# A change to a kernel

A Trainium2 kernel in raw Bass. Each change is traced through the code before it is run; then its result is given, and at the end why.

## The inputs

From the reference program:

~~~python
kernel_name = 'mk_decoder_preln_d1_seqx_r4_8a4c88'
~~~

The reference program's inputs, by name, type and shape:

~~~text
x: float32 [4, 1024, 256]
ctx_1024: float32 [4, 154, 256]
L0_attn_W_in: float32 [256, 1024]
L0_attn_conv_w: float32 [512, 4]
L0_attn_conv_b: float32 [512]
L0_attn_W_x: float32 [512, 32]
L0_attn_W_dt: float32 [512, 512]
L0_attn_b_dt: float32 [512]
L0_attn_A_log: float32 [512, 16]
L0_attn_D: float32 [512]
L0_attn_W_out: float32 [512, 256]
L0_xattn_hW: float32 [256, 256]
L0_xattn_hb: float32 [256]
L0_xattn_cW: float32 [256, 256]
L0_xattn_cb: float32 [256]
L0_xattn_qW: float32 [256, 256]
L0_xattn_qb: float32 [256]
L0_xattn_kW: float32 [256, 256]
L0_xattn_kb: float32 [256]
L0_xattn_vW: float32 [256, 256]
L0_xattn_vb: float32 [256]
L0_xattn_oW: float32 [256, 256]
L0_xattn_ob: float32 [256]
L0_ffn_norm_weight: float32 [256]
L0_ffn_gate_weight: bfloat16 [8, 256]
L0_ffn_gate_bias: bfloat16 [8]
L0_ffn_mlp1_weight: bfloat16 [8, 512, 256]
L0_ffn_mlp1_bias: bfloat16 [8, 512]
L0_ffn_mlp2_weight: bfloat16 [8, 256, 256]
L0_ffn_mlp2_bias: bfloat16 [8, 256]
~~~

## The kernel

This version passes the check below. Parts that the changes do not touch are left out, as marked.

~~~python
from contextlib import ExitStack
import concourse.bass as bass
from concourse import mybir
F32 = mybir.dt.float32
BF16 = mybir.dt.bfloat16
U32 = mybir.dt.uint32
ACT = mybir.ActivationFunctionType
ALU = mybir.AluOpType
AX_X = mybir.AxisListType.X
P = 128
HALF = 512
EPS = 1e-5
# ... lines 13 to 15 left out
def decoder_layer(nc, t, out):
    B, S, D = t["x"].shape
    DI = t["W_dt"].shape[0]
    N = t["A_log"].shape[1]
    KTAPS = t["conv_w"].shape[1]
    PAD = KTAPS - 1
    E = t["gate_wT"].shape[1]
    I = t["mlp2_wT"].shape[1]
    LK = t["ctxT"].shape[1] // B
    DK, CT, TT = D // P, DI // P, S // P
    NH = S // HALF
    TH = TT // NH
    KEYS = LK // 2
# ... lines 29 to 36 left out
    zd = nc.dram_tensor("z_rows", (P, CT * S), F32, kind="Internal").ap().rearrange("p (d t) -> p d t", d=CT)
# ... lines 38 to 40 left out
    with ExitStack() as ctx:
        def sb(name, shape, dt=F32):
            return ctx.enter_context(nc.sbuf_tensor(name, shape, dt))
        def sem(name):
            return ctx.enter_context(nc.semaphore(name))
# ... lines 46 to 84 left out
        mix = sb("mix", [P, TH * D], BF16)
# ... lines 86 to 103 left out
        soft = work[:, 0:CT * NH * HALF].rearrange("p (r t) -> p r t", r=CT * NH)
# ... lines 105 to 170 left out
        ps = ctx.enter_context(nc.psum_tensor("ps", [P, 8, HALF], F32))
        HT_BANKS = 2
        GATE_BANK, LINEAR_BANK = 4, 5
        EVICTED = 2
        SUMMED = TT - EVICTED
        def decay_in(d, alone, opening=False):
# ... lines 177 to 213 left out
        mm_ready = sem("mm_ready")
        act_freed = sem("act_freed")
        dve_freed = sem("dve_freed")
# ... lines 217 to 223 left out
        exp_ready = sem("exp_ready")
        dbu_ready = sem("dbu_ready")
        scan_done = sem("scan_done")
        hT_ready = sem("hT_ready")
        hT_used = sem("hT_used")
# ... lines 229 to 235 left out
        both_u = sem("both_u")
        both_a = sem("both_a")
        p1_ready = sem("p1_ready")
# ... lines 239 to 248 left out
        out_ready = sem("out_ready")
        gate_tanh = sem("gate_tanh")
        z_ready = sem("z_ready")
        z_kept = sem("z_kept")
        z_stored = sem("z_stored")
        z_loaded = [sem("z_loaded0"), sem("z_loaded1")]
# ... lines 255 to 264 left out
        mix_added = sem("mix_added")
        halves = range(NH)
        def x_jobs(tiles):
            return [("X", d, c) for d in tiles for c in halves]
        steps = [("S", d, c) for d in range(CT) for c in halves]
        LAST_STEP = CT * NH - 1
        def tiles_of(kind, c):
            if kind in ("O", "Q", "V"):
                return [(kind, c * TH + a, 0) for a in range(TH)]
            return [(kind, k, c) for k in range(CT if kind == "Y" else DK)]
        def both(kind):
            return tiles_of(kind, 0) + tiles_of(kind, 1)
        head = both("Y") + both("O")
        tail = ([("B", 0, 0), ("C", 0, 0)] + steps[0:2] + tiles_of("N", 0) + steps[2:3] +
                tiles_of("N", 1) + steps[3:4] + [("G", 0, 0)] + steps[4:6] + [("CT", 0, c) for c in halves] + steps[6:])
        all_jobs = (head + both("T") + x_jobs((0, 1)) + both("T2") + x_jobs((2, 3)) + both("Q") + both("PT") +
# ... lines 281 to 289 stand in the diff
        act_late = both("PT") + [("B", 0, 0)] + both("N") + [("CT", 0, c) for c in halves]
        act_order = both("T") + x_jobs((0, 1)) + both("T2") + x_jobs((2, 3)) + act_late
        act_alone = both("T2") + act_late
        dve_order = (both("Y") + both("O") +
                     both("Q") + both("V") + [("C", 0, 0)] + steps[0:2] + [("G", 0, 0)] + steps[2:])
        class Phase:
            def __init__(self, c_row, a_row, with_c, with_a, before):
# ... lines 297 to 303 stand in the diff
                return [len(self.jobs), len(self.taken[0]), len(self.taken[1])]
            def bank(self, job):
                return ps[:, self.banks[self.jobs.index(job)], :]
            def wait_mm(self, eng, job):
                eng.wait_ge(mm_ready, self.before[0] + self.jobs.index(job) + 1)
            def wait_taken(self, eng, job):
                by_dve = job in self.taken[1]
                eng.wait_ge(dve_freed if by_dve else act_freed,
                            self.before[1 + by_dve] + self.taken[by_dve].index(job) + 1)
            def wait_bank(self, eng, job):
                i = self.jobs.index(job)
                same = [n for n in range(i) if self.banks[n] == self.banks[i]]
                if same:
                    self.wait_taken(eng, self.jobs[same[-1]])
            def wait_all_taken(self, eng):
                for by_dve, freed in enumerate((act_freed, dve_freed)):
                    if self.taken[by_dve]:
                        self.wait_taken(eng, self.taken[by_dve][-1])
        total_a = Phase(None, 0, False, True, [0, 0, 0]).total()
        total_both = Phase(0, 1, True, True, [0, 0, 0]).total()
        def phase_between(b):
            if isinstance(b, int) and b == 0:
                return Phase(None, 0, False, True, [0, 0, 0])
            before = [n + (b - 1) * m for n, m in zip(total_a, total_both)]
            if isinstance(b, int):
                return Phase(b - 1, None, True, False, before)
            return Phase(b - 1, b, True, True, before)
        def phase_after(b):
            return Phase(b, b + 1, True, True, [n + b * m for n, m in zip(total_a, total_both)])
        def wait_apart(eng, sem, value):
            eng.wait_ge(sem, value)
            eng.sem_inc(passed, 1)
# ... lines 336 to 342 left out
        KCH = ALLK // 2
# ... lines 344 to 349 left out
        def state(b, hf, it, par):
            return b * N + hf * (N // 2) + it * 2 + par
        ITS = N // 4
        DBU_CREDIT, SCAN_CREDIT, HT_CREDIT, HT_READY_CREDIT = 8, 4, HT_BANKS, 16
        EX_CREDIT = 2
        HALF_CREDIT = 2
# ... lines 356 to 368 left out
        Z_CREDIT = 16
        def z_job(b, hf, it):
            return b * TT + hf * ITS + it
# ... lines 372 to 381 left out
        def _(sp):
# ... lines 383 to 413 left out
            def phases(ph):
# ... lines 415 to 422 left out
                if r is not None and b is not None:
                    ph.wait_mm(sp, ("Y", CT - 1, NH - 1))
                    sp.sem_inc(passed, 1)
                    load_x(b, xn_a, x_in)
                if r is not None:
                    ph.wait_taken(sp, ("Y", CT - 1, NH - 1))
                    sp.dma_start(key_bias.rearrange("p (o f) -> p o f", o=1),
                                 k_rowd[bass.ds(r, 1), :].partition_broadcast(P)).then_inc(key_bias_loaded, 16)
                if r is not None:
                    ph.wait_taken(sp, ("V", TT - 1, 0))
                    sp.dma_start(x2d[bass.ds(r * S, S), :].rearrange("(a p) d -> p a d", p=P),
                                 xt[:, :, :]).then_inc(x2_stored, 16)
                if b is not None:
                    ph.wait_taken(sp, ("B", 0, 0))
                    for q in range(QUARTERS):
                        sp.dma_start(bd[bass.ds(b * N, N), q * QUARTER:(q + 1) * QUARTER],
                                     bc_sb[q * 2 * N:q * 2 * N + N, :]).then_inc(b_stored, 16)
# ... lines 440 to 445 left out
                if r is not None:
                    ph.wait_taken(sp, ("CT", 0, NH - 1))
                    sp.dma_start(combd[bass.ds(r * E, E), :], rows[32:32 + E, :]).then_inc(comb_stored, 16)
                    wait_apart(sp, comb_stored, r * 16 + 16)
            def loop(b, bp):
                def load_res(hf):
                    wait_apart(sp, out_stored, (bp * 2 + hf) * 16 + STORE_CREDIT)
                    sp.dma_start(res[:, :, :],
                                 x2d[bass.ds(bp * S + hf * HALF, HALF), :].rearrange("(a p) d -> p a d", p=P)
                                 ).then_inc(res_loaded, 16)
                def store_out(hf):
                    wait_apart(sp, out_ready, bp * 2 + hf + 1)
                    sp.dma_start(out_rows[bass.ds(bp * S + hf * HALF, HALF), :].rearrange("(a p) d -> p a d", p=P),
# ... lines 459 to 461 left out
                def store_z(hf, it):
                    wait_apart(sp, z_kept, z_job(b, hf, it) + 1)
                    sp.dma_start(zd[:, :, bass.ds(it * P + hf * HALF, P)], z_kept_in[bp is not None]
                                 ).then_inc(z_stored, 16)
# ... lines 466 to 485 stand in the diff
                                             combd[bass.ds(bp * E + it * 2 + par, 1),
                                                   hf * HALF:(hf + 1) * HALF].partition_broadcast(P)
# ... lines 488 to 494 stand in the diff
                if bp is not None:
                    load_res(1)
                loads(1, ITS - 1, ITS)
# ... lines 498 to 504 stand in the diff
                    sp.dma_start(kqd[0:(B - 1) * P, :].rearrange("(b p) f -> p b f", p=P),
                                 flat_res[:, 0:(B - 1) * DK * LK].rearrange("p (b f) -> p b f", b=B - 1)
                                 ).then_inc(fold_stored, 16)
                    sp.dma_start(kqd[(B - 1) * P:B * P, :], kq_all[B - 1]).then_inc(fold_stored, 16)
# ... lines 509 to 511 left out
                    sp.dma_start(k_rowd.rearrange("b (o f) -> o b f", o=1),
                                 k_row.rearrange("o (b f) -> o b f", b=B)).then_inc(fold_stored, 16)
# ... lines 514 to 516 left out
            sp.wait_ge(out_stored, B * 2 * 16 + STORE_CREDIT)
        @block.gpsimd
        def _(pool):
            pool.sem_inc(dbu_ready, DBU_CREDIT)
            pool.sem_inc(aw_ready, EX_CREDIT)
            pool.sem_inc(evict_added, EVICTED)
# ... lines 523 to 534 left out
            def norm_scale(n, row, c):
                tiles = slice(c * TH, (c + 1) * TH)
# ... lines 537 to 539 left out
            def phases(ph):
# ... lines 541 to 548 left out
                if b is not None:
                    ph.wait_mm(pool, ("T2" if r is not None else "T", DK - 1, NH - 1))
# ... lines 551 to 556 left out
                if b is not None:
                    pool.wait_ge(b_loaded[0], b * (2 * ITS) * 16 + 16)
                    for i, job in enumerate(steps):
                        _, d, c = job
                        cols = slice(c * HALF, (c + 1) * HALF)
                        if i < LAST_STEP:
                            ph.wait_taken(pool, job)
                            pool.tensor_tensor(dtu[:, d, cols], dt[:, d, cols], xc[:, d, cols],
                                               ALU.mult).then_inc(dtu_ready[0], 1)
# ... lines 566 to 570 left out
            def state_product(w, par, d):
                pool.wait_ge(hT_ready, (w - 1) * TT + HT_READY_CREDIT)
                pool.tensor_tensor(slot(par, d), dtu[:, d, :], b_bcs[par], ALU.mult).then_inc(dbu_ready, 1)
            def loop(b, bp):
                def weigh(hf, it, par):
                    ex_a = gated_a[1 - par]
                    pool.wait_ge(wbc_loaded[1 - par], (bp * 2 * ITS + hf * ITS + it) * 16 + 16 * par)
                    pool.wait_ge(both_a, state(bp, hf, it, par) * 2 + HALF_CREDIT)
                    pool.tensor_tensor(ex_a, ex_a, wbc[:, 1 - par:2 - par, :].broadcast_to([P, 2, HALF]),
                                       ALU.mult).then_inc(aw_ready, 1)
                def add_evicted(hf, it, par):
                    for e in range(EVICTED):
                        pool.wait_ge(evict_ready, (state(b, hf, it, par) - 1) * EVICTED + e + 1)
                        pool.tensor_tensor(stage[:, e, :], stage[:, e, :], evicted[:, e, :],
                                           ALU.add).then_inc(evict_added, 1)
                def body(hf, it, par, first):
                    if hf == 0 and first:
                        return
                    w = state(b, hf, it, par)
                    pool.wait_ge(b_loaded[par], (b * 2 * ITS + hf * ITS + it) * 16 + 16)
                    for d in range(CT):
                        state_product(w, par, d)
                    add_evicted(hf, it, par)
                    if bp is not None:
                        weigh(hf, it, par)
                if b is None:
# ... lines 597 to 605 stand in the diff
                        ph.wait_taken(pool, ("Y", d, c))
                        cols = slice(c * HALF, (c + 1) * HALF)
                        pool.tensor_tensor(xc[:, d, cols], xc[:, d, cols], dt[:, d, cols],
                                           ALU.mult).then_inc(gated[0], 1)
            over_rows(pool, phases, loop)
        @block.scalar
        def _(act):
            act.sem_inc(g_ready, 1)
            act.sem_inc(l_ready, 1)
            act.sem_inc(z_stored, Z_CREDIT)
# ... lines 616 to 627 left out
            def scale_weights():
# ... lines 629 to 631 left out
                act.activation(a_neg[:, :], a_neg[:, :], ACT.Copy, scale=-1.0).then_inc(act_scaled, 1)
                act.activation(w_out[:, :, :], w_out[:, :, :], ACT.Copy, scale=0.5).then_inc(act_scaled, 1)
            def keep_folded(first, last_one):
                act.wait_ge(w_fold, (FOLD_LOADS + 1) * 16)
                for i in range(first, min(last_one, len(fold_jobs))):
# ... lines 637 to 640 left out
                    if what == "WQH":
                        act.activation(wqh[:, k, :], bank[:, 0:D], ACT.Copy)
                        last = act.activation(bq[:, k, :], bank[:, D:D + 1], ACT.Identity, bias=fbias[:, 0, k:k + 1])
                    elif what in "ckv":
                        dst = cT[:, k, keys] if what == "c" else kT[k][:, keys]
                        last = act.activation(dst, bank[:, 0:KCH], ACT.Identity,
                                              bias=fbias[:, 1 + "ckv".index(what), k:k + 1])
                    elif what == "KQ":
                        for i in range(B // 2):
                            last = act.activation(kq_all[c * (B // 2) + i][:, k * LK:(k + 1) * LK],
                                                  bank[:, i * LK:(i + 1) * LK], ACT.Copy)
                    elif what == "KROW":
                        last = act.activation(k_row[:, keys], bank[0:1, 0:KCH], ACT.Copy)
                    elif what == "WQO":
                        last = act.activation(w_qo[:, k, :], bank[:, 0:D], ACT.Copy)
                    elif what == "OROW":
                        last = act.activation(o_row[0:1, :], bank[0:1, 0:D], ACT.Copy)
                    else:
                        last = act.activation(vo_all[k // 4][:, k % 4 * D:(k % 4 + 1) * D], bank[0:KEYS, 0:D], ACT.Copy)
                    last.then_inc(fold_kept, 1)
            def phases(ph):
# ... lines 662 to 684 left out
                    for _, k, _ in tiles_of("N", c):
# ... lines 686 to 694 left out
                def score_exps(c):
                    act.wait_ge(negm_ready, r * NH + c + 1)
                    for job in tiles_of("Q", c):
                        a = job[1]
                        act.activation(probs[:, a, :], probs[:, a, :], ACT.Exp,
                                       scale=float(D) ** -0.5, bias=negm[:, a:a + 1], accum_out=rsum[:, a:a + 1]
# ... lines 701 to 720 left out
                        for job in tiles_of("PT", c):
# ... lines 722 to 775 left out
            def decay(b, alone, hf, it, par, d, opening=False, back=1):
                wait_apart(act, scan_done, state(b, hf, it, par) * CT + (d + 1 - (2 if alone or opening else back))
                           + SCAN_CREDIT)
                act.activation(decay_in(d, alone, opening), dt[:, d, :], ACT.Exp,
                               scale=a_neg[:, bass.ds(it * 2 + (d * N + hf * (N // 2) + par), 1)]
                               ).then_inc(exp_ready, 1)
            def loop(b, bp):
# ... lines 783 to 785 left out
                def evict(hf, it, par):
                    w = state(b, hf, it, par) - 1
                    n = it * 2 + (hf * (N // 2) + par - 1)
                    wait_apart(act, evict_added, w * EVICTED + EVICTED)
                    for e in range(EVICTED):
                        wait_apart(act, hT_ready, w * TT + (e + 1 + HT_READY_CREDIT))
                        act.activation(evicted[:, e, :], ps[:, e % HT_BANKS, :], ACT.Copy,
                                       scale=c_tok[:, e, bass.ds(n, 1)]).then_inc(evict_ready, 1)
                def gate_chain(hf, it, par, j):
                    s = state(bp, hf, it, par)
                    bank = ps[:, GATE_BANK, :]
                    def relu():
                        wait_apart(act, p1_ready, s * 4 + (j * 2 + 1))
                        act.activation(bank, bank, ACT.Relu, scale=-1.0,
                                       bias=bias1[:, bass.ds(it * 8 + (par * 4 + j), 1)]).then_inc(both_gate, 1)
                    def tanh_neg():
                        wait_apart(act, both_gate, s * 2 + (j + 1))
                        act.activation(gate_t[:, j, :], bank, ACT.Tanh, scale=-ALPHA / 2, bias=shift[:, 1:2]
                                       ).then_inc(both_tanh, 1)
                        wait_apart(act, both_tanh, s * 2 + (j + 1))
                        act.activation(bank, bank, ACT.Identity, bias=shift[:, 0:1]).then_inc(both_neg, 1)
                    return relu, tanh_neg
# ... lines 808 to 828 stand in the diff
                    bank = ps[:, LINEAR_BANK, :]
                    wait_apart(act, p1_ready, state(bp, hf, it, par) * 4 + (j * 2 + 2))
                    act.activation(bank, bank, ACT.Relu, scale=-1.0,
                                   bias=bias1[:, bass.ds(it * 8 + (par * 4 + 2 + j), 1)]).then_inc(both_linear, 1)
                def clip(n):
                    bank = ps[:, LINEAR_BANK, :]
                    wait_apart(act, both_linear, n)
                    act.activation(bank, bank, ACT.Relu, scale=-1.0, bias=shift[:, 2:3]).then_inc(both_clipped, 1)
                def body(hf, it, par, first):
                    n = state(0, hf, it, par)
# ... lines 839 to 841 left out
                    if hf == 0 and first:
# ... lines 843 to 850 left out
                            linear_in(hf, it, par, 1)
                        else:
                            keep_folded(n * FOLD_STEP, (n + 1) * FOLD_STEP)
# ... lines 854 to 861 stand in the diff
                    decay(b, bp is None, hf, it, par, 1)
                    if bp is not None:
                        for part in chains[0]:
# ... lines 865 to 871 left out
                        chains[1][0]()
                    decay(b, bp is None, hf, it, par, 3)
                    if bp is None:
# ... lines 875 to 881 stand in the diff
                def expert_only(hf, it, par):
                    ex_g, ex_t, ex_l, _ = ex_sets[par]
                    s = state(bp, hf, it, par)
                    n = state(0, hf, it, par)
                    col = it * 8 + par * 4
                    for j in range(2):
                        if j == 0:
                            wait_apart(act, u_ready, n - 1 + EX_CREDIT)
                        wait_apart(act, p1_ready, s * 4 + (j * 2 + 1))
                        act.activation(ex_g[:, j, :], ps[:, GATE_BANK, :], ACT.Relu, scale=-1.0,
                                       bias=bias1[:, bass.ds(col + j, 1)]).then_inc(g_ready, 1)
                        if j == 0:
                            wait_apart(act, a_ready, n - 1 + EX_CREDIT)
                        wait_apart(act, p1_ready, s * 4 + (j * 2 + 2))
                        act.activation(ex_l[:, j, :], ps[:, LINEAR_BANK, :], ACT.Relu, scale=-1.0,
                                       bias=bias1[:, bass.ds(col + (2 + j), 1)]).then_inc(l_ready, 1)
                    wait_apart(act, g_ready, n * 2 + 3)
                    act.activation(ex_t, ex_g, ACT.Tanh, scale=-ALPHA / 2, bias=shift[:, 1:2]
                                   ).then_inc(t_ready, 1)
                if b is None:
                    with act.Fori(0, 2) as hf:
                        for it in range(ITS):
                            for par in range(2):
                                expert_only(hf, it, par)
                    return
                if bp is None:
# ... lines 908 to 919 stand in the diff
                                  res[:, :, :]).then_inc(out_stored, 16)
            over_rows(act, phases, loop)
        @block.vector
        def _(dve):
            links = {"a": 0, "c": 0}
            LINKS_A, LINKS_C = 4, 19
            def link(ph, kind, ins):
                row, per_row = (ph.a_row, LINKS_A) if kind == "a" else (ph.c_row, LINKS_C)
                n = links[kind] % per_row + 1
                links[kind] += 1
                ins.then_inc(chain[kind], 1)
                wait_apart(dve, chain[kind], row * per_row + n)
            dve.sem_inc(scan_done, SCAN_CREDIT)
            dve.sem_inc(hT_used, HT_CREDIT)
            dve.sem_inc(a_ready, EX_CREDIT)
            dve.sem_inc(u_ready, EX_CREDIT)
            dve.sem_inc(both_u, HALF_CREDIT)
            dve.sem_inc(both_a, HALF_CREDIT)
            dve.sem_inc(mix_taken, 1)
            def norm_stats(ph, n, src, c):
                kind, row = ("a", ph.a_row) if n == 0 else ("c", ph.c_row)
                tiles = range(c * TH, (c + 1) * TH)
# ... lines 942 to 951 left out
            def norm_apply(ph, n, src, dst, done, c):
                dve.wait_ge(rstd_ready[n], (ph.a_row if n == 0 else ph.c_row) * NH + c + 1)
                for a in range(c * TH, (c + 1) * TH):
                    dve.tensor_scalar(dst[:, a, :], src[:, a, :], mv[:, a, 0:1], rstd[:, a:a + 1],
                                      ALU.subtract, ALU.mult).then_inc(done, 1)
            def phases(ph):
                r, b = ph.c_row, ph.a_row
                def convolve(d):
# ... lines 960 to 964 left out
                    dve.tensor_scalar(v, xp[:, d % 2, 0:S], conv_w[:, d, 0:1], chan[:, 0, d:d + 1],
                                      ALU.mult, ALU.add).then_inc(conv_done, 1)
# ... lines 967 to 979 left out
                def step(i):
                    _, d, c = steps[i]
# ... lines 982 to 992 left out
                def score_max(c):
                    tiles = slice(c * TH, (c + 1) * TH)
                    dve.wait_ge(key_bias_loaded, r * 16 + 16)
                    for job in tiles_of("Q", c):
# ... lines 997 to 1001 left out
                    ph.wait_taken(dve, tiles_of("Q", c)[-1])
                    dve.tensor_scalar(negm[:, tiles], mx[:, tiles], -(float(D) ** -0.5), None, ALU.mult
                                      ).then_inc(negm_ready, 1)
                def mean_square(c):
                    tiles = slice(c * TH, (c + 1) * TH)
# ... lines 1007 to 1040 left out
                if r is not None:
                    for c in halves if b is not None else (1,):
                        score_max(c)
                    for c in halves:
                        tiles = slice(c * TH, (c + 1) * TH)
# ... lines 1046 to 1094 left out
                if b is not None:
# ... lines 1096 to 1108 left out
                    _, d, c = steps[LAST_STEP]
                    cols = slice(c * HALF, (c + 1) * HALF)
# ... lines 1111 to 1116 left out
            def scan(w, par, d, decays):
                dve.wait_ge(exp_ready, w * CT + d + 1)
                dve.wait_ge(dbu_ready, w * CT + d + 1 + DBU_CREDIT)
                h = slot(par, d)
                dve.tensor_tensor_scan(h, decays, h, 0.0, ALU.mult, ALU.add).then_inc(scan_done, 1)
            def route(ph):
                r = ph.c_row
                ph.wait_mm(dve, ("G", 0, 0))
                dve.tensor_tensor(lg16[:, :, :], ph.bank(("G", 0, 0))[:, 0:TT * E].rearrange("p (a e) -> p a e", e=E),
                                  gate_b[:, :, :].broadcast_to([P, TT, E]), ALU.add).then_inc(dve_freed, 1)
# ... lines 1127 to 1149 left out
                dve.tensor_tensor(comb[:, :, :], eq[:, 0, :, :], eq[:, 1, :, :], ALU.add).then_inc(comb_ready, 1)
            def loop(b, bp):
                def accumulate(hf, it, par, a):
                    w = state(b, hf, it, par) - 1
                    n = it * 2 + (hf * (N // 2) + par - 1)
                    dve.wait_ge(hT_ready, w * TT + (a + 1 + HT_READY_CREDIT))
                    dve.scalar_tensor_tensor(stage[:, a, :], ps[:, a % HT_BANKS, :], c_tok[:, a, bass.ds(n, 1)],
                                             stage[:, a, :], ALU.mult, ALU.add).then_inc(hT_used, 1)
                def finalize(hf, part):
                    flat16 = xc16[:, hf * TH:(hf + 1) * TH, :].rearrange("p a d -> p (a d)")
                    flat = res[:, :, :].rearrange("p a d -> p (a d)")
                    first_half, last_half = slice(0, HALF), slice(HALF, 2 * HALF)
                    if part == 0:
# ... lines 1163 to 1194 stand in the diff
                                          ALU.mult).then_inc(gated[1], 1)
                def gate_product(s, j):
                    wait_apart(dve, both_neg, s * 2 + j + 1)
                    dve.scalar_tensor_tensor(gate_t[:, j, :], gate_t[:, j, :], 1.0, ps[:, GATE_BANK, :],
                                             ALU.add, ALU.mult).then_inc(both_u, 1)
                def linear_product(s, par, j):
                    wait_apart(dve, both_clipped, s * 2 + j + 1)
                    wait_apart(dve, both_u, s * 2 + j + 1 + HALF_CREDIT)
                    if j == 0:
                        wait_apart(dve, p2_ready, s - 1 + EX_CREDIT)
                    dve.scalar_tensor_tensor(gated_a[par][:, j, :], ps[:, LINEAR_BANK, :], 1.0 - LIMIT,
                                             gate_t[:, j, :], ALU.add, ALU.mult).then_inc(both_a, 1)
# ... lines 1207 to 1243 left out
                def expert_only(hf, it, par, first):
# ... lines 1245 to 1254 left out
                    dve.tensor_scalar(ex_l, ex_l, 2 * LIMIT, -1.0, ALU.min, ALU.mult).then_inc(lin_ready, 1)
                    wait_apart(dve, neg_ready, n + 1)
                    dve.scalar_tensor_tensor(ex_t, ex_t, 1.0, ex_g, ALU.add, ALU.mult).then_inc(u_ready, 1)
# ... lines 1258 to 1260 left out
                    dve.scalar_tensor_tensor(ex_a, ex_l, 1.0 + LIMIT, ex_t, ALU.add, ALU.mult
                                             ).then_inc(a_ready, 1)
                    dve.wait_ge(wbc_loaded[par], (bp * 2 * ITS + hf * ITS + it) * 16 + 16)
                    dve.wait_ge(a_ready, n + 1 + EX_CREDIT)
                    dve.tensor_tensor(ex_a, ex_a, wbc[:, par:par + 1, :].broadcast_to([P, 2, HALF]),
                                      ALU.mult).then_inc(aw_ready, 1)
                    if second:
                        for part in range(2, 5):
                            finalize(0, part)
                if b is None:
# ... lines 1271 to 1287 stand in the diff
            over_rows(dve, phases, loop)
            assert links == {"a": LINKS_A * 2, "c": LINKS_C * 2}
        @block.tensor
        def _(pe):
            pe.sem_inc(p2_ready, EX_CREDIT)
            pe.sem_inc(hT_ready, HT_READY_CREDIT)
            def fold(first, last_one):
                if first == 0:
                    pe.wait_ge(w_fold, (FOLD_LOADS + 1) * 16)
                    phase_between(0).wait_taken(pe, steps[-1])
                for i in range(first, min(last_one, len(fold_jobs))):
                    what, k, c = fold_jobs[i]
                    bank = ps[:, FOLD_BANKS[i % 2], :]
                    cols = slice(k * P, (k + 1) * P)
# ... lines 1302 to 1326 left out
            def transposes(ph, job, src, idn):
                _, k, c = job
                ph.wait_bank(pe, job)
                for a in range(TH):
                    mm = pe.transpose(ph.bank(job)[:, a * P:(a + 1) * P], src[:, c * TH + a, k * P:(k + 1) * P],
                                      idn[:, :])
                mm.then_inc(mm_ready, 1)
            def phases(ph):
                r, b = ph.c_row, ph.a_row
                if r is None:
                    pe.wait_ge(consts, 6)
                for job in ph.jobs:
                    if job[0] == "Y":
                        continue
# ... lines 1341 to 1350 stand in the diff
                ph.wait_bank(pe, job)
                if a == 0:
                    pe.wait_ge(act_scaled, 3)
                if a == 2:
                    pe.wait_ge(mix_taken, r * 2 + 1)
                pe.wait_ge(w_out_loaded, r * 16 + 16)
                for count in gated:
                    pe.wait_ge(count, r * CT + (a // TH + 1) * (CT // 2))
                product(ph.bank(job)[:, 0:D], [(xc[:, d, a * P:(a + 1) * P], w_out[:, d, :])
                                               for d in range(CT)]).then_inc(mm_ready, 1)
            def job_t(ph, r, b, job):
                pe.wait_ge(xn_a_ready, b * TT + (job[2] + 1) * TH)
                transposes(ph, job, xn_a, ident)
            def job_x(ph, r, b, job):
                _, d, c = job
# ... lines 1366 to 1368 left out
                ph.wait_taken(pe, ("T", DK - 1, c))
                product(ph.bank(job), [(w_in[:, k, d * P:(d + 1) * P], xnT[:, k, c * HALF:(c + 1) * HALF])
                                       for k in range(DK)]).then_inc(mm_ready, 1)
            def job_t2(ph, r, b, job):
                pe.wait_ge(xn_c_ready, r * TT + (job[2] + 1) * TH)
                transposes(ph, job, xn_c, ident)
            def job_q(ph, r, b, job):
# ... lines 1376 to 1378 left out
                ph.wait_taken(pe, ("T2", DK - 1, a // TH))
                dst = ph.bank(job)[:, 0:LK]
                product(dst, [(xcT[:, k, a * P:(a + 1) * P], kq[:, k, :]) for k in range(DK)]).then_inc(mm_ready, 1)
            def job_pt(ph, r, b, job):
                _, k, c = job
                pe.wait_ge(probs_ready, r * TT + (c + 1) * TH)
# ... lines 1385 to 1389 left out
            def job_v(ph, r, b, job):
                a = job[1]
                ph.wait_bank(pe, job)
                ph.wait_taken(pe, ("PT", 1, a // TH))
# ... lines 1394 to 1417 left out
            def job_s(ph, r, b, job):
                _, d, c = job
# ... lines 1420 to 1422 left out
            def job_n(ph, r, b, job):
                _, k, c = job
# ... lines 1425 to 1460 left out
            def loop(b, bp):
                if bp is not None:
                    pe.wait_ge(dve_scaled, 5)
                def transpose_states(w, par, tiles):
                    pe.wait_ge(scan_done, w * CT + CT + SCAN_CREDIT)
                    for a in tiles:
                        if EVICTED <= a < 2 * EVICTED:
                            pe.wait_ge(evict_ready, w * EVICTED + (a - EVICTED + 1))
                        else:
                            pe.wait_ge(hT_used, w * SUMMED + (a + 1 if a < EVICTED else a - EVICTED + 1))
                        for d in range(CT):
                            mm = pe.transpose(ps[:, a % HT_BANKS, d * P:(d + 1) * P],
                                              slot(par, d)[:, a * P:(a + 1) * P], ident[:, :])
                        mm.then_inc(hT_ready, 1)
# ... lines 1475 to 1500 left out
                def up(hf, it, par, j, g):
                    taken = both_a if g else both_u
                    pe.wait_ge(taken, state(bp, hf, it, par) * 2 + (j + HALF_CREDIT))
# ... lines 1504 to 1510 left out
                def z_product(hf, it, par):
                    pe.wait_ge(hT_used, state(b, hf, it, par) * SUMMED + 1)
# ... lines 1513 to 1517 left out
                def body(hf, it, par, first):
                    n = state(0, hf, it, par)
                    def transposes_of(tiles):
                        transpose_states(state(b, hf, it, par) - 1, 1 - par, tiles)
                    if hf == 0 and first:
                        if bp is not None:
                            pe.wait_ge(scan_done, state(b, hf, it, par) * CT + (2 + SCAN_CREDIT))
                            up(hf, it, par, 0, 0)
                            up(hf, it, par, 0, 1)
                            phase_between(b).wait_taken(pe, ("CT", 0, NH - 1))
                            phase_between(b).wait_taken(pe, steps[5])
                            bias_product(hf)
# ... lines 1530 to 1536 stand in the diff
                        if hf == 0 and isinstance(it, int):
                            up(0, 0, 0, 1, 0)
                            up(0, 0, 0, 1, 1)
# ... lines 1540 to 1550 left out
                    if bp is None:
                        fold(n * FOLD_STEP + 1, (n + 1) * FOLD_STEP)
                    if bp is not None:
                        up(hf, it, par, 1, 0)
# ... lines 1555 to 1561 stand in the diff
                def expert_only(hf, it, par, first):
                    if not (hf == 0 and first):
                        up_products(hf, it, par, 0)
                    down(hf, it, par, (0,))
                    up_products(hf, it, par, 1)
                    if hf == 0 and first:
                        bias_product(hf)
                    down(hf, it, par, (1,))
                    if hf == 1 and isinstance(it, int) and par == 1:
                        bias_product(hf)
                if b is None:
                    turns(pe, expert_only)
                else:
                    if bp is None:
                        turns_apart(body)
# ... lines 1577 to 1595 stand in the diff
    import numpy as np
    from concourse.bass_utils import run_bass_kernel_spmd
    v = {name: np.asarray(a) for name, a in inputs.items()}
    attn, cross, ffn = "L0_attn_", "L0_xattn_", "L0_ffn_"
    E, I2, D = v[ffn + "mlp1_weight"].shape
    w1 = v[ffn + "mlp1_weight"].reshape(E, I2 // 2, 2, D).transpose(0, 3, 2, 1).reshape(E, D, I2)
    b1 = v[ffn + "mlp1_bias"].reshape(E, I2 // 256, 128, 2).transpose(2, 0, 3, 1).reshape(128, E * I2 // 128)
# ... lines 1603 to 1623 left out
~~~

## The check

Each version is built for the chip and then run in the instruction-level simulator with its race detector on. The run must end, and the outputs must be finite and agree with the reference within bounds. A version can fail by a data race, a semaphore race, a deadlock, NaN or inf, wrong values, a read of memory that it has not written, or a refusal by the build. The simulator fills memory that was never written with NaN and refuses most reads of bytes that still belong to an earlier tile. The race detector takes semaphore waits and drains, with what follows from them, as order. Queue order serves between TensorE's matmuls and transposes, except in the row-tile case below; on another engine it does not order a compute instruction's write after an earlier compute instruction's read, whatever the distance. It also counts as data races, when nothing orders them, two engines on one PSUM bank and 32-partition quadrant, reads included; two matmuls from different row tiles of one tiling mode into one bank and quadrant; and two Pool instructions in which different Q7 cores both read or both write the same 16 partitions, the cores being counted from each operand's start partition. A wait on an engine's compute instruction covers its earlier compute instructions. Most reads of SBUF or PSUM bytes last written under another tensor's name are refused, padding included.

## Change 1, to the kernel above

~~~diff
--- before.py
+++ after.py
@@ -281,9 +281,16 @@
                     both("V") + tail)
         alone_jobs = (head + [job for c in halves for kind in ("T2", "Q") for job in tiles_of(kind, c)] +
                       [job for c in halves for kind in ("PT", "V") for job in tiles_of(kind, c)] + tail)
-        y_banks = dict(zip(both("Y"), (0, 1, 2, 3, 4, 5, 0, 1)))
-        BANK_ORDER = (2, 3, 6, 7, 4, 5, 0, 1)
-        late_banks = {**y_banks, **dict(zip(steps, (2, 3, 4, 5, 6, 7, 0, 1))),
+        def banks_of(with_c):
+            low, high = (0, 1, 2, 3), (4, 5, 6, 7)
+            x_banks = {**dict(zip(both("T"), high)), **dict(zip(x_jobs((0, 1)), high)),
+                       **dict(zip(x_jobs((2, 3)), high))} if with_c else {
+                           **dict(zip(both("T"), low)), **dict(zip(x_jobs((0, 1)), high)),
+                           **dict(zip(x_jobs((2, 3)), low))}
+            return {**dict(zip(both("Y"), (2, 3, 4, 5, 0, 1, 2, 3))), **dict(zip(both("O"), high + low)), **x_banks,
+                    **dict(zip(both("T2"), low)), **dict(zip(both("Q"), low + high)), **dict(zip(both("PT"), low)),
+                    **dict(zip(both("V"), high + low)), ("B", 0, 0): 4, ("C", 0, 0): 5, **late_banks}
+        late_banks = {**dict(zip(steps, (2, 3, 4, 5, 6, 7, 0, 1))),
                       **{("N", k, c): (6, 0)[c] + k for c in halves for k in range(DK)}, ("G", 0, 0): 0,
                       ("CT", 0, 0): 0, ("CT", 0, 1): 1}
         kinds_a = ("T", "X", "B", "C", "S")
@@ -297,7 +304,8 @@
                 self.c_row, self.a_row, self.before = c_row, a_row, before
                 self.jobs = [j for j in (all_jobs if with_a else alone_jobs)
                              if (with_a if j[0] in kinds_a else with_c)]
-                self.banks = [late_banks.get(j, BANK_ORDER[i % 8]) for i, j in enumerate(self.jobs)]
+                banks = banks_of(with_c)
+                self.banks = [banks[j] for j in self.jobs]
                 self.taken = [[j for j in order if j in self.jobs]
                               for order in (act_order if with_a else act_alone, dve_order)]
             def total(self):
@@ -466,20 +474,24 @@
                 def load_head():
                     wait_apart(sp, dbu_ready, (b + 1) * (N * CT) + DBU_CREDIT)
                     sp.dma_start(w_out[:, :, :].rearrange("p k n -> p (k n)"), w_outd).then_inc(w_out_loaded, 16)
-                    wait_apart(sp, exp_ready, (b + 1) * (N * CT))
+                    wait_apart(sp, hT_ready, (b + 1) * (N * TT) - TT + HT_READY_CREDIT)
                     for c in halves:
                         wait_apart(sp, z_stored, z_job(b, c, ITS) * 16 + Z_CREDIT)
-                        sp.dma_start(dt[:, :, c * HALF:(c + 1) * HALF], zd[:, :, c * HALF:(c + 1) * HALF]
+                        sp.dma_start(soft[:, c * CT:(c + 1) * CT, :], zd[:, :, c * HALF:(c + 1) * HALF]
                                      ).then_inc(z_loaded[c], 16)
                     wait_apart(sp, hT_ready, (b + 1) * (N * TT) + HT_READY_CREDIT)
                     load_x(b, xt, [xt_loaded, xt_loaded])
-                def loads(hf, first, last, opening=False):
+                def loads(hf, first, last, opening=False, turning=False):
                     with sp.Fori(first, last) as it:
                         for par in range(2):
                             if b is not None and not opening:
                                 load_b(b, hf, it, par)
-                                if par == 0:
-                                    store_z(hf, it - 1)
+                                if hf == 0 and par == 0:
+                                    store_z(0, it - 1)
+                                if turning and par == 0:
+                                    store_z(0, ITS - 1)
+                                if hf == 1 and par == 1:
+                                    store_z(1, it)
                             if bp is not None:
                                 wait_apart(sp, aw_ready, state(bp, hf, it, par) - 1 + EX_CREDIT)
                                 sp.dma_start(wbc[:, par:par + 1, :],
@@ -488,7 +500,8 @@
                                              ).then_inc(wbc_loaded[par], 16)
                 loads(0, 0, 1, True)
                 loads(0, 1, ITS)
-                loads(1, 0, 2)
+                loads(1, 0, 1, turning=True)
+                loads(1, 1, 2)
                 if bp is not None:
                     store_out(0)
                 loads(1, 2, ITS - 1)
@@ -498,7 +511,6 @@
                 if b is None:
                     store_out(1)
                 else:
-                    store_z(1, ITS - 1)
                     load_head()
                 if bp is None:
                     sp.wait_ge(fold_kept, len(fold_jobs))
@@ -597,9 +609,9 @@
                     return
                 pool.wait_ge(y_zeroed, b + 1)
                 turns(pool, body)
+                add_evicted(1, ITS, 0)
                 if bp is not None:
                     weigh(1, ITS, 0)
-                add_evicted(1, ITS, 0)
                 ph = phase_after(b)
                 for c in halves:
                     for d in range(CT // 2):
@@ -808,21 +820,19 @@
                 def keep_z(hf, it):
                     n = z_job(b, hf, it)
                     wait_apart(act, z_stored, n * 16 + Z_CREDIT)
-                    if bp is not None and isinstance(it, int) and hf == 1:
-                        wait_apart(act, out_ready, bp * 2 + 1)
                     wait_apart(act, z_ready, n + 1)
                     act.activation(z_kept_in[bp is not None], ps[:, 0, :].rearrange("p (d t) -> p d t", d=CT), ACT.Copy
                                    ).then_inc(z_kept, 1)
-                def gate_tanhs():
-                    for c in halves:
-                        wait_apart(act, z_loaded[c], b * 16 + 16)
-                        for d in range(CT):
-                            act.activation(soft[:, c * CT + d, :], dt[:, d, c * HALF:(c + 1) * HALF], ACT.Tanh,
-                                           scale=0.5).then_inc(gate_tanh, 1)
-                def late_linear(hf, it):
+                def gate_tanhs(c, tiles):
+                    wait_apart(act, z_loaded[c], b * 16 + 16)
+                    for d in tiles:
+                        act.activation(dt[:, d, c * HALF:(c + 1) * HALF], soft[:, c * CT + d, :], ACT.Tanh,
+                                       scale=0.5).then_inc(gate_tanh, 1)
+                def late_linear(hf, it, par):
                     bank = ps[:, LINEAR_BANK, :]
-                    col = 4 * E - 1 if isinstance(it, int) and it == 0 else it * 8 - 1
-                    wait_apart(act, p1_ready, state(bp, hf, it, 0) * 4)
+                    turning = isinstance(it, int) and it * 2 + par == 0
+                    col = 4 * E - 1 if turning else it * 8 + (par * 4 - 1)
+                    wait_apart(act, p1_ready, state(bp, hf, it, par) * 4)
                     act.activation(bank, bank, ACT.Relu, scale=-1.0, bias=bias1[:, bass.ds(col, 1)]
                                    ).then_inc(both_linear, 1)
                 def linear_in(hf, it, par, j):
@@ -854,8 +864,9 @@
                         return
                     if bp is None or not (hf == 0 and isinstance(it, int) and it == 0):
                         decay(b, bp is None, hf, it, par, 0)
-                    if bp is not None and par == 0:
-                        late_linear(hf, it)
+                    turning = hf == 1 and isinstance(it, int) and it == 0
+                    if bp is not None and (par == hf or turning):
+                        late_linear(hf, it, par)
                     evict(hf, it, par)
                     if bp is not None:
                         clip(s * 2)
@@ -875,7 +886,7 @@
                         keep_folded(n * FOLD_STEP + 1, (n + 1) * FOLD_STEP)
                     else:
                         chains[1][1]()
-                    if par == 1:
+                    if par == 1 - hf:
                         keep_z(hf, it)
                     elif bp is not None:
                         linear_in(hf, it, par, 1)
@@ -908,12 +919,12 @@
                     turns_apart(body)
                 else:
                     turns(act, body)
-                if bp is not None:
-                    late_linear(1, ITS)
+                gate_tanhs(0, range(2))
                 evict(1, ITS, 0)
                 if bp is not None:
                     clip(state(bp, 1, ITS, 0) * 2)
-                gate_tanhs()
+                gate_tanhs(0, range(2, CT))
+                gate_tanhs(1, range(CT))
                 if bp is not None:
                     wait_apart(act, out_ready, bp * 2 + 2)
                     act.dma_start(out_rows[bass.ds(bp * S + HALF, HALF), :].rearrange("(a p) d -> p a d", p=P),
@@ -1163,32 +1174,37 @@
                         dve.wait_ge(p2_ready, state(bp, hf, ITS - 1, 1) + 1 + EX_CREDIT)
                         dve.wait_ge(res_loaded, (bp * 2 + hf) * 16 + 16)
                         if b is not None:
-                            wait_apart(dve, z_stored, z_job(b, hf, ITS) * 16 + Z_CREDIT)
+                            wait_apart(dve, z_stored, (z_job(b, 1, 0) + 1 if hf == 0 else z_job(b, 1, ITS)) * 16
+                                       + Z_CREDIT)
                         dve.tensor_copy(mix[:, first_half], ps[:, 6, :])
                     elif part == 1:
                         dve.tensor_copy(mix[:, last_half], ps[:, 7, :]).then_inc(mix_taken, 1)
                     elif part == 2:
                         dve.wait_ge(mix_taken, bp * 2 + hf + 2)
-                        dve.tensor_tensor(mix[:, :], mix[:, :], flat16, ALU.add).then_inc(mix_added, 1)
+                        dve.scalar_tensor_tensor(mix[:, :], mix[:, :], 1.0, flat16, ALU.mult, ALU.add
+                                                 ).then_inc(mix_added, 1)
                     elif part == 3:
                         dve.wait_ge(mix_added, bp * 2 + hf + 1)
-                        dve.tensor_tensor(flat[:, first_half], mix[:, first_half], flat[:, first_half], ALU.add)
+                        dve.scalar_tensor_tensor(flat[:, first_half], mix[:, first_half], 1.0, flat[:, first_half],
+                                                 ALU.mult, ALU.add)
                     else:
-                        dve.tensor_tensor(flat[:, last_half], mix[:, last_half], flat[:, last_half], ALU.add
-                                          ).then_inc(out_ready, 1)
-                def gate(c):
+                        dve.scalar_tensor_tensor(flat[:, last_half], mix[:, last_half], 1.0, flat[:, last_half],
+                                                 ALU.mult, ALU.add).then_inc(out_ready, 1)
+                def gate(c, tiles):
                     cols = slice(c * HALF, (c + 1) * HALF)
-                    for d in range(CT):
+                    for d in tiles:
                         wait_apart(dve, gate_tanh, b * CT * NH + c * CT + d + 1)
-                        dve.scalar_tensor_tensor(dt[:, d, cols], soft[:, c * CT + d, :], 1.0, dt[:, d, cols],
+                        dve.scalar_tensor_tensor(dt[:, d, cols], dt[:, d, cols], 1.0, soft[:, c * CT + d, :],
                                                  ALU.add, ALU.mult)
-                def skip_and_gate(ph, c):
+                def skip(ph, c):
                     cols = slice(c * HALF, (c + 1) * HALF)
                     for d in range(CT):
                         job = ("Y", d, c)
                         ph.wait_mm(dve, job)
                         dve.scalar_tensor_tensor(xc[:, d, cols], xc[:, d, cols], chan[:, 2, d:d + 1],
                                                  ph.bank(job), ALU.mult, ALU.add).then_inc(dve_freed, 1)
+                def gated_product(ph, c):
+                    cols = slice(c * HALF, (c + 1) * HALF)
                     for d in range(CT // 2, CT):
                         ph.wait_taken(dve, ("Y", d, c))
                         dve.tensor_tensor(xc[:, d, cols], xc[:, d, cols], dt[:, d, cols],
@@ -1271,17 +1287,23 @@
                     turns(dve, expert_only)
                 else:
                     turns(dve, body)
+                    ph = phase_after(b)
+                    gate(0, range(2))
                     if bp is not None:
                         linear_product(state(bp, 1, ITS, 0) - 1, 1, 1)
-                    for a in range(EVICTED, TT):
+                    for a in range(EVICTED, 6):
                         accumulate(1, ITS, 0, a)
-                    ph = phase_after(b)
-                    for c in halves:
-                        gate(c)
-                        if bp is not None and c == 1:
-                            finalize(1, 0)
-                            finalize(1, 1)
-                        skip_and_gate(ph, c)
+                    gate(0, range(2, CT))
+                    skip(ph, 0)
+                    for a in range(6, TT):
+                        accumulate(1, ITS, 0, a)
+                    gated_product(ph, 0)
+                    if bp is not None:
+                        finalize(1, 0)
+                        finalize(1, 1)
+                    gate(1, range(CT))
+                    skip(ph, 1)
+                    gated_product(ph, 1)
                 if bp is not None:
                     for part in range(2 if b is not None else 0, 5):
                         finalize(1, part)
@@ -1341,10 +1363,15 @@
                     {"O": job_o, "T": job_t, "X": job_x, "T2": job_t2, "Q": job_q,
                      "PT": job_pt, "V": job_v, "B": job_b, "C": job_c, "S": job_s, "N": job_n, "G": job_g,
                      "CT": job_ct}[job[0]](ph, r, b, job)
-            def job_y(ph, r, job):
-                if job == ("Y", 0, 0):
-                    pe.wait_ge(hT_used, (r + 1) * (N * SUMMED) + HT_CREDIT)
+            def job_y(ph, r, job, experts):
+                _, d, c = job
+                if d == 0:
+                    pe.wait_ge(hT_used, (r + 1) * (N * SUMMED) - (TT - TH if c == 0 else 0) + HT_CREDIT)
+                if c == 0 and d == 0:
                     pe.wait_ge(evict_added, r * (N * EVICTED) + (N * EVICTED + EVICTED))
+                if c == 0 and d == 2 and experts is not None:
+                    pe.wait_ge(both_u, state(experts, 1, ITS, 0) * 2 + HALF_CREDIT)
+                    pe.wait_ge(both_a, state(experts, 1, ITS, 0) * 2 + HALF_CREDIT)
                 transposes(ph, job, stage, ident)
             def job_o(ph, r, b, job):
                 a = job[1]
@@ -1530,7 +1557,9 @@
                         else:
                             fold(n * FOLD_STEP, (n + 1) * FOLD_STEP)
                         return
-                    if par == 0:
+                    if hf == 1 and par == 1:
+                        pe.wait_ge(z_kept, z_job(b, hf, it) + 1)
+                    elif par == 0 and (hf == 0 or isinstance(it, int)):
                         pe.wait_ge(z_kept, z_job(b, hf, it))
                     transposes_of((0, 1))
                     if bp is not None:
@@ -1555,7 +1584,7 @@
                         if hf == 1 and isinstance(it, int) and par == 1:
                             bias_product(hf)
                         down(hf, it, par, (0,))
-                    if par == 1:
+                    if par == 1 - hf:
                         z_product(hf, it, par)
                     if bp is not None:
                         up(hf, it, par, 1, 1)
@@ -1577,19 +1606,19 @@
                     else:
                         turns(pe, body)
                     last, ph = state(b, 1, ITS - 1, 1), phase_after(b)
-                    pe.wait_ge(z_kept, z_job(b, 1, ITS))
                     transpose_states(last, 1, (0, 1))
                     if bp is not None:
                         late_down(1, ITS, 0)
-                    transpose_states(last, 1, range(2, TT))
+                    transpose_states(last, 1, range(2, 6))
                     for job in tiles_of("Y", 0):
-                        job_y(ph, b, job)
+                        job_y(ph, b, job, bp)
+                    transpose_states(last, 1, range(6, TT))
                 if bp is not None:
                     for back in range(lag, 0, -1):
                         down_products(state(bp, 1, ITS - 1, 1) + 1 - back, (2 - back) % 2, (E - back) * 2 * D)
                 if b is not None:
                     for job in tiles_of("Y", 1):
-                        job_y(ph, b, job)
+                        job_y(ph, b, job, bp)
             over_rows(pe, phases, loop)
 def kernel(**inputs):
     import concourse.bacc as bacc
~~~

### Trace

1. The diff, in order.
   - Banks: `banks_of(with_c)` replaces `BANK_ORDER`, moving the PSUM bank of every job before `tail`; Y now uses 2,3,4,5,0,1,2,3.
   - SP `load_head`: z goes to `soft` instead of `dt`; the `exp_ready` wait becomes an `hT_ready` wait.
   - SP `loads`: z of half 1 is stored at par 1, with a `turning` case.
   - Pool: `add_evicted(1, ITS, 0)` goes before `weigh`.
   - ACT: `keep_z` loses an `out_ready` wait and runs at `par == 1 - hf`; `gate_tanhs` reads `soft`, writes `dt` and is split; `late_linear` takes `par`.
   - DVE: `finalize` waits on another z count and uses `scalar_tensor_tensor`; `gate`, `skip` and `gated_product` are split and reordered.
   - PE: `job_y` gets finer waits, the `z_kept` waits move, and tiles 6 and 7 are transposed after the Y jobs of half 0.

2. Sizes. `ITS` = `N // 4`. One z job per token tile gives `TT` = 2·ITS. `TH` is 4 from `TT - TH` and the eight-entry lists, so TT = 8, ITS = 4, N = 16, CT = 4, DK = 2. `SUMMED` is 6.

3. Bank table. T, T2 and PT have 4 jobs each; O, Q and V have 8; B, C, S, N, G and CT are named. No kind lacks a bank. With both rows: O on 4..7,0..3; T on 4..7 after O 0..3; X(0,1) on 4..7 after T; T2 on 0..3 after O 4..7; X(2,3) on 4..7; Q on 0..7; PT on 0..3; V on 4..7,0..3; B on 4, C on 5. `wait_bank` waits for the last earlier user in `self.jobs`. ACT's order follows PE's job order; DVE takes G before S2, but G's bank 0 was last held by N(0,1), an ACT job, so no cycle forms. In the alone order, T2 of half 1 on banks 2,3 waits for Q tiles 2,3, which depend on T2 of half 0 and not on T2 of half 1. Job O with a = 2 still gets bank 6, matching `if a == 2: pe.wait_ge(mix_taken, r * 2 + 1)`. The table closes.

4. z stores. Half 0 stores z 0,1,2 in `loads(0, 1, ITS)`. `turning` stores (0,3) at par 0, then (1,0) at par 1; the later loops store (1,1), (1,2), (1,3). That is eight in job order. `keep_z` number n waits for n stores, so two z stores are never in flight together and the count is unambiguous. The store of (1,it) sits behind `load_b` of par 1, while its z is kept in body (1,it,0), which does not need that later wbc load. No cycle.

5. PSUM bank 0 around z. `z_product` waits `hT_used >= state*6 + 1`; with credit 2 that is five of the previous state's six accumulates, up to tile 6, the last on bank 0. Afterwards, at hf 1 par 1, PE waits `z_kept >= z_job(b,1,it)+1` before new transposes. At the turn it waits for `z_job(b,1,0)`, four jobs of this row. The last z is kept in body (1,3,0), and body (1,3,1) waits for it, so the removed wait before the last transposes is replaced.

6. Is `mix` overwritten too early, if `z_kept_in` lies there for a paired row? `finalize(0, 0)` now waits for five stores, including (1,0). `keep_z(1,1)` follows `z_ready` from PE, whose `hT_used` wait is met by DVE accumulates of body (1,1,0). A wait on an instruction covers DVE's earlier ones, so this holds if half 0's finalize parts precede that body. Their placement is left out. Nor is it visible whether `finalize(0, 0)` comes after the accumulates that z (1,0) needs. `bias_product` at (1,0,1) does not settle it. This stays an unseen dependency.

7. Late linear. hf 0: par 0 finishes the previous par 1. Turning: column `4 * E - 1`. hf 1 par 1: column `it*8 + 3`, which is par 0's j = 1 column in `linear_in`, and `p1_ready` at `state*4` covers that state. Body (1,3,1) runs `linear_in(..., 1)` itself, so removing the final `late_linear` is right; `clip` then finds its count.

8. `soft` as DMA target. The old ACT write to `soft` came after `evict`'s `hT_ready` wait, which also implied the final scans. The new wait `(b+1)*128 - 8 + 16` covers all transposes up to state (1,3,0), hence par 0's slots. The last state writes par 1. If `soft` is exactly slot 0 (both hold CT·1024 elements), this is the exact condition; `slot` and `decay_in` are left out.

9. Does `gate_tanhs(0, range(2))` overwrite `dt` while the last decays read it? ACT queue order does not suffice. `decay` for d = 3 waits for `scan_done` of the last state: three scans normally, two when alone. Each scan waited for its own `exp_ready`, so exps 0 and 1 have finished: exactly tiles 0,1. Tiles 2,3 and half 1 come after `evict`, whose `hT_ready` wait follows `transpose_states`' wait for all four scans. The dropped `exp_ready` wait is thereby covered.

10. Gate arithmetic. DVE computes `(dt + 1.0) * soft` with tanh in `dt`, z in `soft`: the old product with operands exchanged. `gate_tanh` counts run d 0..3 of c 0, then c 1, as the wait numbers them. `gated_product` and Pool wait for Y taken, whose increments follow `gate` on DVE, covering `dt` and `xc`.

11. Y early. Y(0,0) waits `hT_used` at `(r+1)*96 - 4 + 2`, meaning tiles 2,3, and all `evict_added`, meaning tiles 0,1: the stage tiles of half 0. Banks 2,3 come first; banks 4,5 wait for all `both_u` and `both_a`. In the alone case, `evict_added` follows ACT's `evict`, after its `keep_folded`. Transposes of tiles 6,7 then use banks 0,1, waiting for tiles 4,5. DVE accumulates 2..5, skips half 0, then accumulates 6,7. Y(0,1) on bank 0 waits for the full `hT_used`; Y(2,1) on bank 2 waits for Y(0,0).

12. Tail cycles. PE transposes 0,1 precede `late_down`; ACT evicts; Pool adds before `weigh`; DVE's `linear_product` needs ACT's clip after `evict`. ACT's first tanh needs `load_head`'s z load, which needs only main-body work (`dbu_ready`, state 14's transposes, z stores). No instruction in that chain waits for the tail.

13. `scalar_tensor_tensor` with 1.0, mult, add takes the same SBUF operands as the add it replaces, and `scalar_tensor_tensor` is used elsewhere in the kernel. The Trainium skill gives VectorE fp32 internal compute, so multiplication by one leaves the value unchanged.

14. Weighing. No fault follows from the printed lines. The riskiest new access is the in-place tanh write to `dt`; `wait_apart(act, scan_done, ...)` in the d = 3 decay closes it for tiles 0,1, and `evict`'s `hT_ready` wait closes the rest. The unseen finalize placement and work layout leave some risk of a deadlock or race. The forecast is a pass.

Verdict before the run: it passes the check (chance of passing: 74 in 100).

### Result

The version passed the check. It also gave the right result on a Trainium2 chip.

## Why change 1 passed

A near version failed with a data race:

~~~text
PsumBankConflict: PSUM bank conflict (core 0): DVE READ(ps) and the earlier PE WRITE(ps) both use PSUM bank 4, partitions 0-31, and nothing orders them: the earlier instruction is PE instruction #769 and engine DVE is only synchronized with PE instructions through #765.
Prior Instruction I-7670 :  PE Matmult out=[dt.float32@ps_set+2304:[[4096, 128], [1, 256]]] in=[dt.float32@w_out_set+768:[[1024, 128], [1, 256]], dt.float32@xc_set+3200:[[4096, 128], [1, 128]]] start_tensor_calc=False stop_tensor_calc=True tile_size=(128, 128) tile_position=(0, 0)  update:S[mm_ready]++1
[cut]
~~~

From that version to this one (the hunks that bear on the fault; 3 others are left out):

~~~diff
--- before.py
+++ after.py
@@ -282,13 +282,13 @@
         alone_jobs = (head + [job for c in halves for kind in ("T2", "Q") for job in tiles_of(kind, c)] +
                       [job for c in halves for kind in ("PT", "V") for job in tiles_of(kind, c)] + tail)
-        def halves_of(kind, banks):
-            return {(kind, a, 0): (banks[a // 2], a % 2) for a in range(TT)}
         def banks_of(with_c):
-            x_early = (0, 1, 2, 3) if with_c else (4, 5, 6, 7)
-            return {**dict(zip(both("Y"), (2, 3, 4, 5, 0, 1, 2, 3))), **halves_of("O", (4, 5, 6, 7)),
-                    **dict(zip(both("T"), (0, 1, 2, 3))), **dict(zip(x_jobs((0, 1)), x_early)),
-                    **dict(zip(both("T2"), (4, 5, 6, 7))), **dict(zip(x_jobs((2, 3)), (0, 1, 2, 3))),
-                    **halves_of("Q", (4, 5, 6, 7)), **dict(zip(both("PT"), (4, 5, 6, 7))),
-                    **halves_of("V", (2, 3, 0, 1)), ("B", 0, 0): 4, ("C", 0, 0): 5, **late_banks}
+            low, high = (0, 1, 2, 3), (4, 5, 6, 7)
+            x_banks = {**dict(zip(both("T"), high)), **dict(zip(x_jobs((0, 1)), high)),
+                       **dict(zip(x_jobs((2, 3)), high))} if with_c else {
+                           **dict(zip(both("T"), low)), **dict(zip(x_jobs((0, 1)), high)),
+                           **dict(zip(x_jobs((2, 3)), low))}
+            return {**dict(zip(both("Y"), (2, 3, 4, 5, 0, 1, 2, 3))), **dict(zip(both("O"), high + low)), **x_banks,
+                    **dict(zip(both("T2"), low)), **dict(zip(both("Q"), low + high)), **dict(zip(both("PT"), low)),
+                    **dict(zip(both("V"), high + low)), ("B", 0, 0): 4, ("C", 0, 0): 5, **late_banks}
         late_banks = {**dict(zip(steps, (2, 3, 4, 5, 6, 7, 0, 1))),
                       **{("N", k, c): (6, 0)[c] + k for c in halves for k in range(DK)}, ("G", 0, 0): 0,
@@ -306,5 +306,5 @@
                              if (with_a if j[0] in kinds_a else with_c)]
                 banks = banks_of(with_c)
-                self.banks = [banks[j] if isinstance(banks[j], tuple) else (banks[j], None) for j in self.jobs]
+                self.banks = [banks[j] for j in self.jobs]
                 self.taken = [[j for j in order if j in self.jobs]
                               for order in (act_order if with_a else act_alone, dve_order)]
@@ -312,6 +312,5 @@
                 return [len(self.jobs), len(self.taken[0]), len(self.taken[1])]
             def bank(self, job):
-                bank, half = self.banks[self.jobs.index(job)]
-                return ps[:, bank, :] if half is None else ps[:, bank, half * D:(half + 1) * D]
+                return ps[:, self.banks[self.jobs.index(job)], :]
             def wait_mm(self, eng, job):
                 eng.wait_ge(mm_ready, self.before[0] + self.jobs.index(job) + 1)
@@ -322,7 +321,5 @@
             def wait_bank(self, eng, job):
                 i = self.jobs.index(job)
-                bank, half = self.banks[i]
-                same = [n for n in range(i) if self.banks[n][0] == bank and
-                        (None in (half, self.banks[n][1]) or self.banks[n][1] == half)]
+                same = [n for n in range(i) if self.banks[n] == self.banks[i]]
                 if same:
                     self.wait_taken(eng, self.jobs[same[-1]])
~~~

The likeliest place to break is the new PSUM bank table: `job_o` on PE fills one product while DVE drains the previous one. Here `dict(zip(both("O"), high + low))` gives the eight O jobs banks 4, 5, 6, 7, 0, 1, 2, 3, one each. `wait_bank` compares whole banks, so a job enters a bank that an earlier job in `self.jobs` used only after `wait_taken` for the last such job.

The near version packed two O jobs per bank: `halves_of("O", (4, 5, 6, 7))` put O 0 and O 1 in bank 4, and its `wait_bank` let different halves pass without a wait. The message shows this. Output offset 2304 is 4·512 + 256, the second half of bank 4. `xc_set+3200` is 3·1024 + 128, so token tile 1, d = 3: the last matmul of O 1, PE #769. DVE was synchronized only through #765, four PE instructions earlier, which fits the end of O 0; its read was likely the drain of O 0.

The deciding rule is that two engines may not use one bank and 32-partition quadrant unordered, even at disjoint columns. The check, the message and the Trainium skill's PSUM page agree; on that page the collision is a real chip error.

The trace in hindsight. Step 3 decided it, through the whole-bank `wait_bank` and the O bank list; the near version's failure lies there, though step 14 ranked the `dt` tanh write as riskier. Two descriptions are wrong without touching the verdict. Step 1 says that every job before `tail` moves bank, but O 2 and O 3 keep banks 6 and 7, as `BANK_ORDER` gave them. Step 14 calls the tanh write to `dt` in-place, but `gate_tanhs` reads `soft` and writes `dt`, as step 1 says.

The recounts hold: five z stores in step 6, column `it*8 + 3` in step 7, (b+1)·128 − 8 + 16 in step 8, and `(r+1)*96 - 4 + 2` in step 11.

Step 6 rested on the unseen finalize placement and on where `z_kept_in` lies; step 8 on the unseen `slot` and `decay_in`. The pass settles these doubts for the check, and the correct chip result agrees for the run made; the unseen layout itself stays unprinted.

To carry over. When a change reassigns PSUM banks to jobs, check that every two jobs sharing a bank and quadrant are ordered against the other engine's drain by the whole bank, because disjoint columns do not separate engines.
